# A change to a kernel

A Trainium2 kernel in raw Bass. Each change is traced through the code before it is run; then its result is given, and at the end why.

## The inputs

From the reference program:

~~~python
kernel_name = 'mk_vit_tower_cls_d1_tok_img256_r4_d1f86f'
~~~

The reference program's inputs, by name, type and shape:

~~~text
x: float32 [64, 64, 64, 1]
cls_tok: float32 [1, 1, 64]
L0_tok_p_w: float32 [3, 32]
L0_tok_p_b: float32 [32]
L0_tok_fw1: float32 [4, 32, 32, 12, 12, 2]
L0_tok_fw2: float32 [4, 32, 32, 12, 12, 2]
L0_tok_w_w: float32 [4, 32, 32]
L0_tok_w_b: float32 [4, 32]
L0_tok_bn_g: float32 [4, 32]
L0_tok_bn_b: float32 [4, 32]
L0_tok_q_w: float32 [32, 1]
L0_tok_q_b: float32 [1]
L0_attn_kln_weight: float32 [8, 1, 8]
L0_attn_kln_bias: float32 [8, 1, 8]
L0_attn_vln_weight: float32 [8, 1, 8]
L0_attn_vln_bias: float32 [8, 1, 8]
L0_ffn_router_w: float32 [8, 64]
L0_ffn_w1: float32 [8, 64, 64]
L0_ffn_b1: float32 [8, 64]
L0_ffn_w2: float32 [8, 64, 64]
L0_ffn_b2: float32 [8, 64]
~~~

## The kernel

This version passes the check below. Parts that the changes do not touch are left out, as marked.

~~~python
import numpy as np
import concourse.bass as bass
from concourse import mybir
from contextlib import ExitStack
BATCH, SIDE, CHANNELS, LAYERS = 64, 64, 32, 4
KX_HALF, KY = 12, 12
KX = 2 * KX_HALF
KYH = KY // 2
POSITIONS = SIDE * SIDE
SAMPLES = BATCH * POSITIONS
QUAD = 4
QUADS = BATCH // QUAD
FEATURE_ROWS = 3
PASSES = LAYERS - 1
# ... lines 15 to 19 left out
TOKENS = SIDE + 1
LN_EPS = 1e-5
SLOTS = BATCH // 2 + 1
GRID_LINE = np.linspace(0.0, 1.0, SIDE, dtype=np.float32)
GRID_SPREAD = float(np.mean((GRID_LINE.astype(np.float64) - 0.5) ** 2))
def transform_tables():
    kx = np.concatenate([np.arange(KX_HALF), [-KX_HALF], -np.arange(1, KX_HALF)]).astype(np.float64)
    ky = np.arange(KY, dtype=np.float64)
    pos = np.arange(SIDE, dtype=np.float64)
    ang = 2 * np.pi * np.outer(pos, ky) / SIDE
    fy = np.zeros((2, QUAD, 32, 2, KY, QUAD))
    for half in range(2):
        for j in range(QUAD):
            fy[half, j, :, 0, :, j] = np.cos(ang[half * 32:half * 32 + 32])
            fy[half, j, :, 1, :, j] = -np.sin(ang[half * 32:half * 32 + 32])
    fy = fy.reshape(2, 128, 96).transpose(1, 0, 2)
    fyt = np.zeros((QUAD, 32, 2, 32))
    for half in range(2):
        fyt[:, :, half, 0:KY] = np.cos(ang[half * 32:half * 32 + 32])
        fyt[:, :, half, KY:2 * KY] = -np.sin(ang[half * 32:half * 32 + 32])
    ang = 2 * np.pi * np.outer(pos, kx) / SIDE
    fx = np.zeros((2, SIDE, 2, KX))
    fx[0, :, 0], fx[1, :, 0] = np.cos(ang), np.sin(ang)
    fx[0, :, 1], fx[1, :, 1] = -np.sin(ang), np.cos(ang)
    fx2 = np.zeros((2, 4, 16, 2, 2, 2, 2, KX))
    for tile in range(4):
        for i in range(16):
            h, bb = tile // 2, tile % 2
            g, xx = i // 4, i % 4
            for layout, x in ((0, 16 * tile + i), (1, 16 * g + 8 * h + 4 * bb + xx)):
                for s in range(2):
                    fx2[layout, tile, i, s, :, s] = fx[:, x]
    fx2 = fx2.reshape(2, 128, 192).transpose(1, 0, 2)
    order = (np.arange(4)[:, None] + 4 * np.arange(16)[None, :]).reshape(-1)
    ang = 2 * np.pi * np.outer(kx, pos[order]) / SIDE
    ix = np.zeros((2, KX, 2, SIDE))
    ix[0, :, 0], ix[1, :, 0] = np.cos(ang), -np.sin(ang)
    ix[0, :, 1], ix[1, :, 1] = np.sin(ang), np.cos(ang)
    ix2 = np.zeros((128, 128))
# ... lines 59 to 69 stand in the diff
    grids[1] = GRID_LINE[None, :]
    p = np.arange(128)
    ident = np.eye(128, dtype=np.float32)
    average = (p[:, None] % 32 == p[None, :] % 32).astype(np.float32) / QUAD
    image_of = (p[:, None] // 32 == np.arange(32)[None, :]).astype(np.float32)
    split_rows = (p[:, None] % 64 == np.arange(32)[None, :]).astype(np.float32)
    head = np.arange(64) // HEAD_DIM
    heads = (head[:, None] == head[None, :]).astype(np.float32) / np.float32(TOKENS)
    heads = np.concatenate([heads, heads])
    sign = np.zeros((128, 1), np.float32)
    sign[0:32], sign[32:64] = 0.5, -0.5
    real = (p < 32).astype(np.float32)[:, None]
    ones = np.ones((128, 1), np.float32)
    line = np.tile(GRID_LINE - np.float32(0.5), (128, 1))
    picks = np.tile(np.repeat(np.eye(EXPERTS, dtype=np.float32), 64, axis=1), (3, 1))
    falling = np.tile(np.arange(EXPERTS, 0, -1, dtype=np.float32), (128, 1))
    return (grids.reshape(FEATURE_ROWS, POSITIONS),
            np.ascontiguousarray(np.concatenate([ident, average, image_of, heads, falling, split_rows, sign, real,
                                                 ones, line], axis=1)), picks)
def tower_kernel(nc, images, p_rows, p_cols, mode_w, conv_w, conv_t, layer_cols, q_cols, cls_tok, head_rows,
                 router_t, w1_t, b1_cols, w2_rows, b2_rows, fy_d, fx_d, fyt_d, fx2_d, ix_d, iy_d, grids_d, masks_d,
# ... lines 91 to 97 left out
    dram = lambda name, shape: nc.dram_tensor(name, shape, fp32, kind="Internal").ap()
    maps_d = dram("maps", [PASSES, QUADS, 128, POSITIONS])
    mixed_d = dram("mixed_modes", [2 * KX, KYH, CHANNELS, 2 * BATCH])
    half_d = dram("half_inverse", [KY * 2, 4, 16, BATCH * CHANNELS])
    proj_d = dram("projected_modes", [4, KY * KX_HALF * BATCH])
    line_d = dram("projected_half", [KY * 2, 4, 16, BATCH])
    tok_d = dram("token_maps", [BATCH, 8, 512])
    ctx = ExitStack()
    with ctx:
        def sem(name):
            return ctx.enter_context(nc.semaphore(name))
        def sems(name, n=2):
            return [sem(f"{name}{i}") for i in range(n)]
# ... lines 111 to 117 left out
        ps = ctx.enter_context(nc.psum_tensor("ps", [128, 8, 512], fp32))
        view = lambda at, n: arena[:, at:at + n]
        A_MODES = 0
        A_RING = A_MODES + BATCH * KY * KX_HALF
        A_OUT = A_RING + RING * 768
# ... lines 123 to 137 left out
        gtile = [t.rearrange("p (x n) -> p x n", x=16) for t in xhalf]
# ... lines 139 to 141 left out
        last_modes = view(A_G, KY * 768).rearrange("p (y n) -> p y n", y=KY)
        img = view(A_P, POSITIONS)
        first_map = view(A_OUT, POSITIONS)
        part = view(A_OUT + POSITIONS, 48 * CHANNELS).rearrange("p (k c) -> p k c", c=CHANNELS)
# ... lines 146 to 149 left out
        feats = [inputs_r[:, u * POSITIONS:(u + 1) * POSITIONS] for u in range(2)]
        exphigh, explow = small_r[:, 0:1024], small_r[:, 1024:2048]
        packed = view(A_RING, 2560)
        kx_last = view(A_RING + 2560, 768)
        x_last = view(A_RING, 768)
        g_last = view(A_RING + 3328, 1024).rearrange("p (x b) -> p x b", x=16)
        lines = view(A_RING, 2048)
        stream = [*h_out, *h_in, view(A_MODES, POSITIONS), view(A_MODES + POSITIONS, POSITIONS)]
        top = [A_SMALL]
        def take(n):
            top[0] += n
            return view(top[0] - n, n)
        fy = take(192).rearrange("p (h n) -> p h n", h=2)
        fx = take(48)
# ... lines 164 to 170 stand in the diff
        head_mask, falling, split_rows = masks[:, 288:352], masks[:, 352:360], masks[:, 360:392]
        sign, real, ones, line = masks[:, 392:393], masks[:, 393:394], masks[:, 394:395], masks[:, 395:459]
        conv_all = take(128 * (LAYERS + 1))
        wbd = [conv_all[:, 128 * l:128 * l + 128] for l in range(LAYERS)]
        wbd_t = conv_all[:, 128 * LAYERS:]
        lcols = [take(3) for _ in range(LAYERS)]
        qcols = take(2)
        p0, prow = take(32), take(32)
        pcol = take(4)
        prt = take(128)
        p0c, prc = take(32), take(32)
        sums_x2 = take(64)
        sums_oo, sums_ox = take(KY), take(KY)
        weighed = take(KY)
        gam = take(3)
        gam_all = take(6)
        by_x, by_y, junk_x, junk_y = (take(64) for _ in range(4))
        first_row, junk_row = take(64), take(64)
        cols2 = take(2)
        (x2_sum, m_sum, pair_sum, zero_sum, r1, r2, r3, mean, var, root, inv, t2, t4, qp, q4, qbias, eps_col,
         skip_sum, square_sum, unused, f1, f2, f3, f4) = (take(1) for _ in range(24))
        scale = [take(1) for _ in range(LAYERS)]
        shift = [take(1) for _ in range(LAYERS)]
        placed = take(124)
        mode_q = take(32)
        hrows = take(256)
# ... lines 197 to 199 left out
        layer_in = sem("layer_in")
        tables_in, late_in, zeroed, grids_in = sem("tables_in"), sem("late_in"), sem("zeroed"), sem("grids_in")
        img_turned, part_full, spect_full = sem("img_turned"), sem("part_full"), sem("spect_full")
        part_a, part_v, spect_a, spect_v = sem("part_a"), sem("part_v"), sem("spect_a"), sem("spect_v")
        exp_ready, prt_ready, prod_full, conv_exp = sem("exp_ready"), sem("prt_ready"), sem("prod_full"), sem("conv_exp")
        exp_high, exp_low = sem("exp_high"), sem("exp_low")
        squared, gam_ready, gam_full, gam_read = sem("squared"), sem("gam_ready"), sem("gam_full"), sem("gam_read")
        spread_full_0, spread_ev_0 = sem("first_full"), sems("first_ev")
        first_st = sem("first_st")
        f_in, f_high, f_low = sems("f_in"), sem("f_high"), sem("f_low")
        modes_st = sems("modes_st")
        w_in, signed = sems("w_in", RING), sem("signed")
        mix_full, mix_ev, mix_sq = sem("mix_full"), sem("mix_ev"), sem("mix_sq")
        x2_full, x2_ev = sem("x2_full"), sem("x2_ev")
        mix_st, kx_in = sems("mix_st"), sems("kx_in")
        ix_full, ix_ev, ix_st, ix_head = sem("ix_full"), sems("ix_ev"), sems("ix_st"), sem("ix_head")
        cols_ready, cols_full, var_ready, root_ready = (sem("cols_ready"), sem("cols_full"), sem("var_ready"),
                                                        sem("root_ready"))
        norm_ready = sem("norm_ready")
# ... lines 219 to 224 stand in the diff
        q_ready, q_full, q_read = sem("q_ready"), sem("q_full"), sem("q_read")
        z_ready = sem("z_ready")
        pm_full, pm_ev, pm_st = sem("pm_full"), sem("pm_ev"), sem("pm_st")
        kl_in, xl_full, xl_ev, xl_st, gl_in = sem("kl_in"), sem("xl_full"), sem("xl_ev"), sem("xl_st"), sem("gl_in")
        stream_in, fin_full = sems("stream_in", 6), sem("fin_full")
        bank_full, bank_ev, line_st = sem("bank_full"), sem("bank_ev"), sem("line_st")
        vchain = sem("vchain")
        COLS = SLOTS * DIM
        MAPS = (BATCH // 2) * DIM
        TCOLS = SLOTS * 128
        as_slots = lambda t: t.rearrange("p (s d) -> p s d", d=DIM)
        as_heads = lambda t: t.rearrange("p (g d) -> p g d", d=HEAD_DIM)
        top[0] = A_P
        h0, n1, dev, sq, kk, vk, hsum = (take(COLS) for _ in range(7))
        pick = take(256).bitcast(bf16)
        b2p = [take(DIM // 2).bitcast(bf16) for _ in range(3)]
        assert top[0] <= A_SMALL
        top[0] = 0
        n1t = take(TCOLS)
        hid = [n1t] + [take(TCOLS) for _ in range(EXPERTS // 2 - 1)]
        combt = take(TCOLS // 2).bitcast(bf16)
# ... lines 246 to 266 left out
        tok_in, cls_in = sem("tok_in"), sem("cls_in")
        ln_sum, ln_root = sem("ln_sum"), sem("ln_root")
        n1_ready, kv_ready = sem("n1_ready"), sem("kv_ready")
        n2_ready = sem("n2_ready")
        job_full = sems("job_full")
        job_ev = sems("job_ev")
        n2_high = sem("n2_high")
        parted = sem("parted")
        exp_out = sem("exp_out")
        spread_full, spread_ev = sem("spread_full"), sem("spread_ev")
        split_ready = sem("split_ready")
        out_ready = sem("out_ready")
        stored = sem("stored")
# ... lines 280 to 299 left out
        def sync_late_constants(sp):
            for i in range(2):
                rows = slice(64 * i, 64 * i + 64)
                sp.dma_start(router[rows], router_t).then_inc(tok_in, 16)
                sp.dma_start(w1[rows].rearrange("p (e f) -> p e f", e=EXPERTS), w1_t).then_inc(tok_in, 16)
# ... lines 305 to 324 left out
        def spans(a, n):
            return slice(a, a + n), slice(HEADS * a, HEADS * (a + n))
# ... lines 327 to 336 left out
        def scalar_tokens(act):
            def evac(k, dst, rows, width):
                wait_full(act, k)
                src = ps[0:rows, bank(k):bank(k) + 4, :].rearrange("p b n -> p (b n)")[:, 0:width]
# ... lines 341 to 355 left out
            def gelu(p):
                for i, (at, n) in enumerate(PARTS):
# ... lines 358 to 368 left out
        def tensor_tokens(pe):
            def begin(k):
                pe.wait_ge(job_ev[k % 2], k // 2)
            def cols(k, rows, width):
                return ps[rows, bank(k):bank(k) + 4, :].rearrange("p b n -> p (b n)")[:, 0:width]
            def turn(k, tiles, source, rows):
                begin(k)
                for i, t in enumerate(tiles):
                    last = nc.tensor.transpose(cols(k, rows, 2048)[:, 128 * i:128 * i + 128], source[:, t, :],
# ... lines 378 to 380 left out
            low, high = slice(0, 64), slice(64, 128)
# ... lines 382 to 384 left out
            for k, tiles in zip((J_N1T, J_N1T2, J_N1C), groups):
                turn(k, tiles, as_slots(n1), low)
# ... lines 387 to 391 left out
            for e, k in ((0, J_KV), (1, J_KV2)):
                begin(k)
                rows = slice(64 * e, 64 * e + 64)
                for t in range(BATCH // 2):
                    last = nc.tensor.matmul(cols(k, low, 2048)[:, 64 * t:64 * t + 64], k3[rows, t, :],
                                            v3[rows, t, :], start=True, stop=True)
                last.then_inc(job_full[k % 2], 1)
            for k, tiles in ((J_ATT, groups[0]), (J_ATT2, groups[1])):
                for e in range(2):
# ... lines 401 to 403 left out
                    for i, t in enumerate(tiles):
                        last = nc.tensor.matmul(cols(k, slice(64 * e, 64 * e + 64), 2048)[:, 64 * i:64 * i + 64],
# ... lines 406 to 419 left out
            for i, (k, tiles) in enumerate(zip((J_N2T, J_N2T2, J_N2C), groups)):
                pe.wait_ge(n2_ready, i + 1)
                begin(k)
                for j, t in enumerate(tiles):
                    for rows in (low, high):
                        last = nc.tensor.matmul(cols(k, rows, 2048)[:, 128 * j:128 * j + 128], as_slots(n2)[:, t, :],
# ... lines 426 to 431 left out
            for t in range(SLOTS):
                for i, part in enumerate((rth, rtl)):
                    last = nc.tensor.matmul(cols(J_LOG, slice(0, 128), 264)[:, 8 * t:8 * t + 8],
                                            n2r[:, 128 * t:128 * t + 128], part, start=(i == 0), stop=(i == 1))
            last.then_inc(job_full[J_LOG % 2], 1)
            def up(p):
                for i, (at, n) in enumerate(PARTS):
                    k = J_UP + 3 * p + i
                    begin(k)
                    for j, part in enumerate((w1h, w1l)):
                        for c in range(0, n, 512):
                            w = min(512, n - c)
                            last = nc.tensor.matmul(ps[:, bank(k) + c // 512, 0:w], part[:, 128 * p:128 * p + 128],
# ... lines 445 to 449 left out
            for i, tiles in enumerate(groups):
                turn(J_CT + i, tiles, comb3, slice(0, 24))
            for i in range(3):
                wait_evacuated(pe, J_CT + i)
            def second_layer(k, step, c, width, parts, first, last_one):
                weights, tokens = step
                for i, (at, n) in enumerate(parts):
# ... lines 457 to 464 left out
            for p in range(EXPERTS // 2):
                for j, (at, n) in enumerate(SPREAD):
# ... lines 467 to 475 left out
                    if j < 4:
                        if p == 0:
                            for i, bias in enumerate(biases):
# ... lines 479 to 486 left out
            for i, step in enumerate(biases + experts):
# ... lines 488 to 490 left out
            for c in range(16):
                last = nc.tensor.transpose(cols(J_OUT + 2, slice(0, 128), 2048)[:, 128 * c:128 * c + 128],
# ... lines 493 to 495 left out
            nc.tensor.transpose(cols(J_OUT + 3, slice(0, 128), 64), outt[0:64, 2048:2176], ident[0:64, 0:64])\
                .then_inc(job_full[(J_OUT + 3) % 2], 1)
        def vector_first_norms(dve, link, a, n, k):
            sl, hd = spans(a, n)
            at = slice(DIM * a, DIM * (a + n))
# ... lines 501 to 532 left out
        def vector_chain(dve, links):
# ... lines 534 to 537 left out
            for i, (a, n) in enumerate(NORMED):
# ... lines 539 to 544 left out
            dve.wait_ge(fin_full, QUADS)
# ... lines 546 to 561 left out
            def last_norm(i, a, n):
                x3, d3, q3 = (as_slots(t)[:, a:a + n, :] for t in (h1, dev, sq))
                at = slice(DIM * a, DIM * (a + n))
# ... lines 565 to 589 left out
            for i, (k, (at, n)) in enumerate(zip((J_N2T, J_N2T2, J_N2C), PARTS)):
# ... lines 591 to 643 left out
            for p in range(EXPERTS // 2):
                for j, (at, n) in enumerate(SPREAD):
# ... lines 646 to 654 left out
            for i in range(2):
                here = slice(1024 * i, 1024 * i + 1024)
# ... lines 657 to 661 left out
        def layout(l):
            return l % 2
        SETS = {}
        order = []
        for q in range(QUADS + 1):
            for h in range(2):
                if q < QUADS:
# ... lines 669 to 671 left out
        for i, key in enumerate(order):
# ... lines 673 to 676 left out
        def quad_of(l, q):
            return QUADS * l + q
        def slot_use(l, q):
            return QUADS // 2 * l + q // 2
        def mode_of(l, ky):
            return KY * l + ky
        def stores_before(l):
            return 16 * QUADS * l
        def mix_order(l):
            steps = []
            for p in range(KYH):
                steps += [("mix", 2 * p), ("mix", 2 * p + 1)]
                if p and l < PASSES and p < KYH - 1:
                    steps.append(("inverse", p - 1))
            if l < PASSES:
                steps += [("sums", 0), ("inverse", KYH - 2), ("norm", 0), ("inverse", KYH - 1)]
            else:
                steps += [("sums", 0), ("norm", 0)]
# ... lines 695 to 700 stand in the diff
        block = ctx.enter_context(nc.Block())
        @block.sync
        def _(sp):
            for dst, src in ((img[0:BATCH, :], images), (fy.rearrange("p h n -> p (h n)"), fy_d), (fx, fx_d),
                             (masks, masks_d), (p0, p_rows[0:1, :].broadcast_to([128, 32]))):
                sp.dma_start(dst, src).then_inc(tables_in, 16)
            for j in range(QUAD):
                sp.dma_start(pcol[32 * j:32 * j + 32, :], p_cols).then_inc(tables_in, 16)
            sp.wait_ge(zeroed, 4)
            for row in (BATCH, 96):
                sp.dma_start(img[row:row + FEATURE_ROWS, :], grids_d).then_inc(grids_in, 16)
            sp.dma_start(prow[BATCH:BATCH + FEATURE_ROWS, :], p_rows[1:4, :]).then_inc(grids_in, 16)
            def features(u):
                for row in (0, 64):
# ... lines 715 to 732 left out
            def store_columns(ky, a, b, done):
                sp.dma_start(half_d[2 * ky:2 * ky + 2].rearrange("r x g n -> (r x g) n")[:, a:b],
# ... lines 735 to 746 left out
                    sp.wait_ge(ix_full, 2 * mode_of(l, 2 * (p - 2) + 1) + 2)
                for h in range(2):
                    sp.dma_start(kxin[p % 2][64 * h:64 * h + 48].rearrange("k (o n) -> k o n", o=16),
                                 mixed_d[:, p, 16 * h:16 * h + 16, :]).then_inc(kx_in[p % 2], 16)
            def store_inverse(l, ky):
                for g in range(2):
                    sp.wait_ge(ix_ev[g], mode_of(l, ky) + 1)
                if ky < KY - 1:
                    store_columns(ky, 0, 2048, ix_st[ky % 2])
                else:
                    store_columns(ky, 0, HEAD, ix_head)
            def input_load(l, q, h):
                sp.dma_start(half(h_in[q % 2], h), maps_d[l - 1, q, :, 2048 * h:2048 * h + 2048])\
# ... lines 760 to 766 stand in the diff
                    store_modes(l, p)
# ... lines 768 to 775 stand in the diff
                            store_inverse(l, ky)
                for ky in (KY - 2, KY - 1):
                    store_inverse(l, ky)
                sp.wait_ge(ix_st[0], 16 * KYH * (l + 1))
                sp.wait_ge(ix_st[1], 16 * (KYH * (l + 1) - 1))
                sp.wait_ge(ix_head, 16 * (l + 1))
                g_load(0)
                store_columns(KY - 1, HEAD, 2048, ix_st[1])
                sp.wait_ge(ix_st[1], 16 * KYH * (l + 1))
                g_load(1)
            def layer_pass(l):
                for q in range(QUADS):
                    for h in range(2):
                        for pair in range(2):
                            sp.wait_ge(a_free[pair], set_of(l, "out", q, h) + 1)
                        if l < PASSES - 1 or q < QUADS - 2:
                            sp.dma_start(maps_d[l, q, :, 2048 * h:2048 * h + 2048], half(h_out[q % 2], h))\
# ... lines 793 to 798 stand in the diff
                mix(l)
                layer_pass(l)
            FIRST = (QUADS - 2, QUADS - 1)
            CONSUMED = [*FIRST, *range(QUADS - 2)]
            def stream_load(k):
                sp.dma_start(stream[k % 6], maps_d[PASSES - 1, CONSUMED[k]]).then_inc(stream_in[k % 6], 16)
            for s in range(2):
                sp.wait_ge(map_st[s], stores_before(PASSES) - 32)
            for pair in range(2):
                sp.wait_ge(a_full[pair], PER_PASS * PASSES)
            stream_load(2)
            stream_load(3)
            sp.wait_ge(x2_full, mode_of(LAYERS - 1, KY - 1) + 1)
            stream_load(4)
# ... lines 813 to 815 left out
            for k in range(6, QUADS):
                sp.wait_ge(fin_full, k - 5)
                stream_load(k)
            sp.wait_ge(fin_full, QUADS)
# ... lines 820 to 828 left out
            sync_tokens(sp)
        @block.gpsimd
        def _(pool):
            def weights(l, ky):
                pool.dma_start(ring[ky % RING].rearrange("p k n -> p (k n)"), mode_w[l, ky])\
                    .then_inc(w_in[ky % RING], 16)
            def negate(l, ky):
                pool.wait_ge(w_in[ky % RING], 16 * (KY // RING * l + ky // RING + 1))
                for m in range(2):
                    w = ring[ky % RING][64 * m + 32:64 * m + 64, :, 0:32]
                    nc.gpsimd.tensor_scalar(w, w, -1.0, None, ALU.mult).then_inc(signed, 1)
            pool.wait_ge(zeroed, 3)
            for l in range(LAYERS):
                for j in range(QUAD):
# ... lines 843 to 849 stand in the diff
            for j in range(QUAD):
                pool.dma_start(wbd_t[32 * j:32 * j + 32, 32 * j:32 * j + 32], conv_t).then_inc(layer_in, 16)
            pool.dma_start(hrows.rearrange("p (a d) -> p a d", a=4),
                           head_rows.unsqueeze(0).broadcast_to([128, 4, DIM])).then_inc(late_in, 16)
            for ky in range(RING):
                weights(0, ky)
            for s in range(2):
                pool.wait_ge(spread_ev_0[s], 4)
            for j in range(QUAD):
                for r in range(2):
                    for m in range(2):
                        at = 144 * (2 * r + m)
                        dst = modes_run[64 * m + 32 * r:64 * m + 32 * r + 32, 0:32]\
                            .rearrange("p (q j) t n -> p j q (t n)", j=QUAD)[:, j]
# ... lines 864 to 867 left out
            def place(l, batch):
                pool.wait_ge(xs_ev, 2 * quad_of(l, 4 * batch + 3) + 2)
                if batch == 0:
                    pool.wait_ge(x2_full, mode_of(l, KY - 1) + 1)
# ... lines 872 to 880 left out
            for l in range(LAYERS):
                for ky in range(KY):
                    pool.wait_ge(mix_full, mode_of(l, ky) + 1)
                    if ky + RING < KY:
# ... lines 885 to 887 left out
                    else:
                        if ky + RING == KY:
                            negate(l, KY - 1)
                        if l + 1 < LAYERS:
                            weights(l + 1, ky + RING - KY)
                if l + 1 < LAYERS:
                    for ky in range(RING):
                        negate(l + 1, ky)
                    for batch in range(QUADS // 4):
# ... lines 897 to 900 left out
                               packed[32 * k:32 * k + 4, 0:2048].rearrange("i (b n) -> i b n", n=512))\
                    .then_inc(pm_st, 16)
            pool.wait_ge(pm_ev, 2)
            for k in range(2):
                pool.dma_start(proj_d[:, 8192 + 512 * k:8704 + 512 * k], packed[32 * k:32 * k + 4, 2048:2560])\
                    .then_inc(pm_st, 16)
            pool.wait_ge(pm_st, 16 * 6)
            for i in range(4):
                m, ri = i // 2, i % 2
                row = 24 * ri + 12 * m
                pool.dma_start(kx_last[row:row + 12].rearrange("k (y b) -> k y b", b=BATCH),
                               proj_d[i].rearrange("(y k b) -> k y b", y=KY, k=KX_HALF)).then_inc(kl_in, 16)
            pool.wait_ge(xl_ev, 1)
            pool.dma_start(line_d.rearrange("(y r) x g b -> (r x g) y b", r=2),
# ... lines 915 to 921 stand in the diff
            act.wait_ge(zeroed, 5)
            nc.scalar.activation(inputs[0:BATCH, 0:POSITIONS], img[0:BATCH], ACT.Square, accum_out=square_sum[0:BATCH])\
                .then_inc(squared, 1)
            for h in range(2):
                act.wait_ge(part_full, h + 1)
                for ri in range(2):
                    src = ps[0:64, 2 * h:2 * h + 2, 0:384].rearrange("p b (c n) -> p n b c", c=4)
                    last = nc.scalar.copy(part[64 * ri:64 * ri + 64, :, 16 * h:16 * h + 16:2]
                                          .rearrange("p k (b c) -> p k b c", c=4), src[:, 48 * ri:48 * ri + 48])
                last.then_inc(part_a, 1)
            by_run = spect.rearrange("p (a t y k) -> p t y a k", a=4, t=2, y=KYH)
            def spect_part(copy, h):
                src = ps[:, 4 + h, 0:288].rearrange("p (y t a k) -> p t y a k", t=2, a=4, k=KX_HALF)
                for t in range(2):
# ... lines 936 to 942 left out
            for q in range(0, QUADS, 2):
# ... lines 944 to 952 left out
            def mixed_target(l, ky):
                if l < PASSES:
                    return mixed[ky // 2 % 2].rearrange("p (h k e b) -> p e h k b", h=2, e=2, b=BATCH)[:, ky % 2]
                return last_modes[:, ky].rearrange("p (h k b) -> p h k b", h=2, b=BATCH)
            def mix(l):
                for what, n in mix_order(l):
                    if what == "mix":
                        i = mode_of(l, n)
                        act.wait_ge(mix_full, i + 1)
                        if n >= 4 and l < PASSES:
# ... lines 963 to 965 left out
                        if n == 0 and 0 < l < PASSES:
                            for s in range(2):
                                act.wait_ge(map_st[s], stores_before(l))
                            act.wait_ge(h_turned, 2 * QUADS * l)
# ... lines 970 to 977 left out
                    elif what == "inverse":
# ... lines 979 to 984 left out
                    elif what == "norm":
                        act.wait_ge(var_ready, l + 1)
                        nc.scalar.activation(root, var, ACT.Sqrt, bias=eps_col).then_inc(root_ready, 1)
            def relu(l, q, h):
                if q >= 2:
                    act.wait_ge(map_st[q % 2], 32 * slot_use(l, q))
                    act.wait_ge(h_turned, 2 * quad_of(l, q - 2) + 2)
                for pair in range(2):
                    act.wait_ge(a_full[pair], set_of(l, "out", q, h) + 1)
# ... lines 994 to 996 left out
            def square(l, q, h):
                for pair in range(2):
                    act.wait_ge(a_full[pair], set_of(l, "next", q, h) + 1)
# ... lines 1000 to 1003 left out
            def modes_evac(l, q, b):
# ... lines 1005 to 1007 left out
                act.wait_ge(xs_full, 2 * quad_of(l, q) + b + 1)
# ... lines 1009 to 1011 left out
            for l in range(PASSES):
                mix(l)
                act.wait_ge(norm_ready, l + 1)
                for q in range(QUADS + 1):
                    if q < QUADS:
# ... lines 1017 to 1019 left out
                    if q < QUADS:
# ... lines 1021 to 1033 left out
            for g in range(4):
                act.wait_ge(bank_full, g + 1)
# ... lines 1036 to 1043 left out
        def _(pe):
# ... lines 1045 to 1047 left out
            for h in range(2):
                for d in range(8 * h, 8 * h + 8):
                    for yh in range(2):
                        last = nc.tensor.matmul(ps[:, d // 4, 96 * (d % 4):96 * (d % 4) + 96],
                                                blocks[:, yh, d], fy[:, yh, :], start=(yh == 0), stop=(yh == 1))
# ... lines 1053 to 1055 left out
            for ky in range(KY):
                last = nc.tensor.matmul(ps[:, 4 + ky // 6, 48 * (ky % 6):48 * (ky % 6) + 48],
                                        part[:, 4 * ky:4 * ky + 4, :].rearrange("p j c -> p (j c)"), fx,
# ... lines 1059 to 1074 left out
            for q in range(QUADS):
# ... lines 1076 to 1082 left out
            def mode_products(l, ky):
# ... lines 1084 to 1088 left out
                for turn in range(2):
                    for k in range(6):
                        for m in range(2):
                            bank_k = (turn + m) % 2
                            kk_ = 6 * bank_k + k
                            rows = slice(64 * m, 64 * m + 64)
                            last = nc.tensor.matmul(ps[rows, 2 * s + bank_k, 64 * k:64 * k + 64], w[rows, kk_, :],
                                                    modes[rows, :, t, y, kk_], start=True, stop=True)
                    if turn:
                        last.then_inc(mix_full, 1)
                    elif i:
                        pe.wait_ge(x2_ev, i)
                    for m in range(2):
                        b = (turn + m) % 2
                        rows = slice(64 * m, 64 * m + 64)
                        last = nc.tensor.matmul(ps[rows, 4 + b, 0:384].rearrange("p (k b) -> p b k", b=BATCH),
                                                wbd[l][rows, 64 * m:64 * m + 64],
                                                modes[rows, :, t, y, 6 * b:6 * b + 6],
                                                start=True, stop=True)
                last.then_inc(x2_full, 1)
            def inverse(l, p):
                pe.wait_ge(kx_in[p % 2], 32 * (KYH // 2 * l + p // 2 + 1))
                rows = kxin[p % 2].rearrange("k (o e b) -> k e o b", e=2, b=BATCH)
                for e in range(2):
                    i = mode_of(l, 2 * p + e)
                    for g in range(2):
                        pe.wait_ge(ix_ev[1 - g], i + g)
                        for h in range(2):
                            last = nc.tensor.matmul(ps[:, 6 + h, :], ix[64 * h:64 * h + 48, :],
                                                    rows[64 * h:64 * h + 48, e, :, 32 * g:32 * g + 32], start=True,
# ... lines 1119 to 1123 left out
            def mix(l):
# ... lines 1125 to 1128 left out
                else:
# ... lines 1130 to 1132 left out
                    pe.wait_ge(xs_ev, 2 * QUADS * l)
                for what, n in mix_order(l):
                    if what == "mix":
                        mode_products(l, n)
                    elif what == "inverse":
                        inverse(l, n)
                    elif what == "sums":
                        sums(l)
            def free_pair(l, kind, q, h, pair):
                if SETS[kind, q, h]:
                    pe.wait_ge(a_free[pair], set_of(l, kind, q, h))
                else:
                    pe.wait_ge(mix_sq, mode_of(l, KY - 1) + 1)
            def blocks32(w, source, h, pair, last_one):
                for x in range(4):
                    for r in (2 * pair, 2 * pair + 1):
                        rows = slice(32 * r, 32 * r + 32)
                        at = 2048 * h + 512 * x
                        last = nc.tensor.matmul(ps[32 * x:32 * x + 32, r, :], w[rows, 32 * r:32 * r + 32],
                                                source[rows, at:at + 512], start=True, stop=last_one)
                return last
            def out_set(l, q, h):
# ... lines 1155 to 1157 left out
                if l:
                    for pair in range(2):
                        free_pair(l, "out", q, h, pair)
                        blocks32(wbd[l], h_in[s], h, pair, False)
                else:
                    for pair in range(2):
                        free_pair(l, "out", q, h, pair)
                    if q in (0, 8) and h == 0:
                        pe.wait_ge(exp_low, 1)
                        pe.wait_ge(f_low, q // 8 + 1)
                    for i, w in enumerate((exphigh, explow)):
                        for g in range(4):
                            at = 1024 * g + 512 * h
                            nc.tensor.matmul(ps[:, g, :], w[:, 128 * (q % 8):128 * (q % 8) + 128],
# ... lines 1172 to 1190 stand in the diff
                    blocks32(wbd[l + 1], h_out[q % 2], h, pair, True).then_inc(a_full[pair], 1)
            def y_transform(l, q, yh):
                n = quad_of(l, q)
                pe.wait_ge(h_turned, 2 * n + 2)
                if n:
                    pe.wait_ge(xs_ev, 2 * n)
                    pe.wait_ge(y_turned, 2 * n)
                for x in range(4):
                    for r in range(4):
                        rows = slice(32 * r, 32 * r + 32)
                        here = turned[rows, 2048 * yh:2048 * yh + 2048]
                        if layout(l):
                            src = here.rearrange("p (h j e x c) -> p h e x j c", h=2, j=4, e=2, c=32)[:, x // 2, x % 2]
                        else:
                            src = here.rearrange("p (h g n) -> p g h n", h=2, g=4)[:, x]
                        last = nc.tensor.matmul(ps[32 * x:32 * x + 32, 4 + r, :], fyt[rows, yh, :], src,
# ... lines 1207 to 1209 left out
            def x_transform(l, q, b):
                pe.wait_ge(y_turned, 2 * quad_of(l, q) + 2)
                for y in range(3 * b, 3 * b + 3):
                    for r in range(2):
                        for t in range(2):
                            ky = 2 * y + t
                            at = 64 * (KY * r + ky)
                            last = nc.tensor.matmul(ps[64 * t:64 * t + 64, 4 + b, 96 * (y - 3 * b):96 * (y - 3 * b) + 96],
                                                    spectra[:, at:at + 64], fx2[:, layout(l), r, :], start=(r == 0),
                                                    stop=(r == 1))
                last.then_inc(xs_full, 1)
            for l in range(PASSES):
                mix(l)
                for q in range(QUADS + 1):
                    if q < QUADS:
# ... lines 1225 to 1229 left out
                    if q < QUADS:
# ... lines 1231 to 1252 left out
            CONSUMED = [QUADS - 2, QUADS - 1, *range(QUADS - 2)]
            for k, q in enumerate(CONSUMED):
                if k >= 2:
                    pe.wait_ge(stream_in[k % 6], 16 * ((k - 2) // 6 + 1 if k % 6 >= 2 else k // 6))
                for g in range(4):
                    for h in range(2):
                        at = 2048 * h + 512 * g
                        last = nc.tensor.matmul(ps[64 * h:64 * h + 64, g, :], placed[:, 60 - 4 * q:124 - 4 * q],
                                                stream[k % 6][:, at:at + 512], start=(k == 0), stop=False)
                last.then_inc(fin_full, 1)
                if k == 5:
                    pe.wait_ge(kl_in, 64)
                    pe.wait_ge(pm_ev, 2)
                    for b in range(2):
                        last = nc.tensor.matmul(ps[:, 5 + b, 0:384], ix[0:48, :], kx_last[0:48, 384 * b:384 * b + 384],
# ... lines 1268 to 1280 stand in the diff
            links = [0]
            def link(ins):
                links[0] += 1
                ins.then_inc(vchain, 1)
                dve.wait_ge(vchain, links[0])
            tt, ts, stt = nc.vector.tensor_tensor, nc.vector.tensor_scalar, nc.vector.scalar_tensor_tensor
            ttr = nc.vector.tensor_tensor_reduce
            nc.vector.memset(img[64:128, :], 0.0).then_inc(zeroed, 1)
            nc.vector.memset(prow, 0.0).then_inc(zeroed, 1)
            nc.vector.memset(conv_all, 0.0).then_inc(zeroed, 1)
            nc.vector.memset(prt, 0.0).then_inc(zeroed, 1)
            nc.vector.memset(eps_col, BN_EPS).then_inc(zeroed, 1)
            link(nc.vector.memset(placed, 0.0))
            link(nc.vector.memset(pair_sum, 0.0))
# ... lines 1295 to 1297 left out
            nc.vector.transpose(first_map.rearrange("p (h c x) -> p x h c", h=2, x=SIDE),
                                img.rearrange("p (x h y) -> p x h y", h=2, x=SIDE)).then_inc(img_turned, 1)
# ... lines 1300 to 1306 left out
            for h in range(2):
                dve.wait_ge(part_full, h + 1)
                for ri in range(2):
                    src = ps[64:128, 2 * h:2 * h + 2, 0:384].rearrange("p b (c n) -> p n b c", c=4)
                    last = nc.vector.tensor_copy(part[64 * ri:64 * ri + 64, :, 16 * h + 1:16 * h + 16:2]
                                                 .rearrange("p k (b c) -> p k b c", c=4), src[:, 48 * ri:48 * ri + 48])
                last.then_inc(part_v, 1)
            x3 = img[0:BATCH].rearrange("p (x y) -> p x y", y=SIDE)
# ... lines 1315 to 1340 left out
            for q in range(1, QUADS, 2):
# ... lines 1342 to 1364 left out
            def of_mode(l, ky):
                if l < PASSES:
                    return mixed[ky // 2 % 2].rearrange("p (h k e b) -> p e h k b", h=2, e=2, b=BATCH)[:, ky % 2]
                return last_modes[:, ky].rearrange("p (h k b) -> p h k b", h=2, b=BATCH)
            def mode_sums(l, ky):
# ... lines 1370 to 1373 left out
                if ky == 0:
                    buf = spectra if l < PASSES else turned
# ... lines 1376 to 1399 left out
            def norm_sums(l):
                dve.wait_ge(mix_sq, mode_of(l, KY - 1) + 1)
                dve.wait_ge(x2_ev, mode_of(l, KY - 1) + 1)
# ... lines 1403 to 1405 left out
                link(nc.vector.reduce_sum(r1, weighed[:, 1:KY], AX.X))
# ... lines 1407 to 1427 left out
            def mix(l):
                for what, n in mix_order(l):
# ... lines 1430 to 1433 left out
                    elif what == "inverse":
# ... lines 1435 to 1438 left out
                    elif what == "sums":
# ... lines 1440 to 1442 left out
            def turn_map(l, q, h):
                n = quad_of(l, q)
# ... lines 1445 to 1451 left out
            def turn_spectra(l, q):
                n = quad_of(l, q)
# ... lines 1454 to 1456 left out
                for e in range(2):
                    if layout(l):
# ... lines 1459 to 1464 left out
            for l in range(PASSES):
                mix(l)
                for q in range(QUADS + 1):
                    if q:
                        turn_spectra(l, q - 1)
                    if q < QUADS:
# ... lines 1471 to 1484 left out
INPUTS = ["images", "p_rows", "p_cols", "mode_w", "conv_w", "conv_t", "layer_cols", "q_cols", "cls_tok", "head_rows",
          "router_t", "w1_t", "b1_cols", "w2_rows", "b2_rows", "fy", "fx", "fyt", "fx2", "ix", "iy", "grids", "masks",
          "picks"]
def laid_out(x, cls_tok, L0_tok_p_w, L0_tok_p_b, L0_tok_fw1, L0_tok_fw2, L0_tok_w_w, L0_tok_w_b, L0_tok_bn_g,
# ... lines 1489 to 1491 left out
    p_rows = np.concatenate([a(L0_tok_p_w), a(L0_tok_p_b).reshape(1, -1)])
    falling = [0, *range(KX_HALF - 1, 0, -1)]
    f = np.stack([a(L0_tok_fw1), a(L0_tok_fw2)[:, :, :, falling]])
    f = f.transpose(1, 5, 0, 2, 4, 6, 3)
    mode_w = np.stack([f, f[:, :, :, :, :, ::-1]], axis=3).reshape(LAYERS, KY, 128, KX_HALF * 64)
    cols = np.stack([a(L0_tok_w_b), a(L0_tok_bn_g), a(L0_tok_bn_b)], axis=2)
    layer_cols = np.tile(cols, (1, QUAD, 1))
    q_cols = np.stack([np.tile(a(L0_tok_q_w)[:, 0], QUAD), np.tile(a(L0_tok_q_b), 128)], axis=1)
    head_rows = np.stack([a(v).reshape(-1) for v in
                          (L0_attn_kln_weight, L0_attn_kln_bias, L0_attn_vln_weight, L0_attn_vln_bias)])
    fy, fx, fyt, fx2, ix, iy = transform_tables()
    grids, masks, picks = shape_tables()
    return {
        "images": a(x).reshape(BATCH, POSITIONS), "p_rows": p_rows, "p_cols": p_rows.T, "mode_w": mode_w,
        "conv_w": a(L0_tok_w_w), "conv_t": a(L0_tok_w_w)[LAYERS - 1].T, "layer_cols": layer_cols, "q_cols": q_cols,
        "cls_tok": a(cls_tok).reshape(1, DIM),
        "head_rows": head_rows, "router_t": a(L0_ffn_router_w).T, "w1_t": a(L0_ffn_w1).transpose(1, 0, 2),
        "b1_cols": a(L0_ffn_b1).reshape(EXPERTS // 2, 128).T, "w2_rows": a(L0_ffn_w2).reshape(EXPERTS // 2, 128, DIM)
        .transpose(1, 0, 2), "b2_rows": a(L0_ffn_b2), "fy": fy, "fx": fx, "fyt": fyt, "fx2": fx2, "ix": ix, "iy": iy,
# ... lines 1511 to 1518 left out
        array = np.ascontiguousarray(laid[name])
# ... lines 1520 to 1525 left out
~~~

## The check

Each version is built for the chip and then run in the instruction-level simulator with its race detector on. The run must end, and the outputs must be finite and agree with the reference within bounds. A version can fail by a data race, a semaphore race, a deadlock, NaN or inf, wrong values, a read of memory that it has not written, or a refusal by the build. The simulator fills memory that was never written with NaN and refuses most reads of bytes that still belong to an earlier tile.

## Change 1, to the kernel above

~~~diff
--- before.py
+++ after.py
@@ -59,11 +59,12 @@
     ix2[0:48] = ix2[64:112] = (ix / SIDE).reshape(48, 128)
     ang = 2 * np.pi * np.outer(ky, pos) / SIDE
     weight = np.where(ky == 0, 1.0, 2.0)[:, None] / SIDE
-    iy = np.zeros((4, KY, 2, 4, SIDE))
-    for x in range(4):
-        iy[x, :, 0, x], iy[x, :, 1, x] = weight * np.cos(ang), -weight * np.sin(ang)
+    iy = np.zeros((2, 64, 2, SIDE))
+    for x in range(2):
+        rows = np.stack([weight * np.cos(ang), -weight * np.sin(ang)], axis=1).reshape(2 * KY, SIDE)
+        iy[:, 2 * KY * x:2 * KY * x + 2 * KY, x] = rows
     table = lambda a, rows: np.ascontiguousarray(a.reshape(rows, -1), dtype=np.float32)
-    return (table(fy, 128), table(fx, 128), table(fyt, 128), table(fx2, 128), table(ix2, 128), table(iy, 96))
+    return (table(fy, 128), table(fx, 128), table(fyt, 128), table(fx2, 128), table(ix2, 128), table(iy, 128))
 def shape_tables():
     grids = np.ones((FEATURE_ROWS, SIDE, SIDE), np.float32)
     grids[0] = GRID_LINE[:, None]
@@ -164,7 +165,7 @@
         fyt = take(64).rearrange("p (h n) -> p h n", h=2)
         fx2 = take(384).rearrange("p (l r n) -> p l r n", l=2, r=2)
         ix = take(128)
-        iy = take(256)
+        iy = take(128)
         MASKS = 128 + 128 + 32 + 64 + 8 + 32 + 3 + 64
         masks = take(MASKS)
         ident, average, image_of = masks[:, 0:128], masks[:, 128:256], masks[:, 256:288]
@@ -219,6 +220,7 @@
         ld = [sems("ld_a"), sems("ld_b")]
         g_in = sems("g_in")
         map_st = sems("map_st")
+        turn_done = sem("turn_done")
         a_full, a_free = sems("a_full"), sems("a_free")
         h_turned, y_full, y_turned = sem("h_turned"), sem("y_full"), sem("y_turned")
         xs_full, xs_ev = sem("xs_full"), sem("xs_ev")
@@ -695,6 +697,10 @@
             return steps
         def staged(l, batch):
             return (1 if batch % 2 == 0 else 0) + 2 * l + batch // 2
+        def tile_rows(x):
+            at = 64 * (x // 2) + 24 * (x % 2)
+            return slice(at, at + 24)
+        TURNS = (((0, 0), (1, 1)), ((0, 2), (1, 3)), ((0, 1), (1, 0)), ((0, 3), (1, 2)))
         def inverse_evac(copy, ky, g):
             return copy(xhalf[ky % 2].rearrange("p (g b h o) -> p g h b o", g=2, h=2, o=16)[:, g],
                         ps[:, 6:8, :].rearrange("p h (o b) -> p h b o", o=16))
@@ -760,7 +766,7 @@
                   .then_inc(ld[q % 2][h], 16)
             def g_load(q):
                 for x in range(4):
-                    sp.dma_start(gtile[q % 2][24 * x:24 * x + 24], half_d[:, x, :, 128 * q:128 * q + 128])\
+                    sp.dma_start(gtile[q % 2][tile_rows(x)], half_d[:, x, :, 128 * q:128 * q + 128])\
                       .then_inc(g_in[q % 2], 16)
             def mix(l):
                 for p in range(KYH):
@@ -768,8 +774,6 @@
                     if p == 0 and l:
                         for q in range(2):
                             sp.wait_ge(map_st[q], stores_before(l))
-                            for h in range(2):
-                                input_load(l, q, h)
                     bring_back(l, p)
                     if p:
                         for ky in (2 * p - 2, 2 * p - 1):
@@ -793,6 +797,11 @@
                               .then_inc(map_st[q % 2], 16)
                         if l and q + 2 < QUADS:
                             input_load(l, q + 2, h)
+                        elif l + 1 < PASSES and q + 2 >= QUADS:
+                            if h == 0:
+                                sp.wait_ge(map_st[q % 2], stores_before(l) + 32)
+                            for part in (h,) if l else () if h == 0 else range(2):
+                                input_load(l + 1, q + 2 - QUADS, part)
                     if q + 2 < QUADS:
                         g_load(q + 2)
             for l in range(PASSES):
@@ -843,7 +852,7 @@
                     pool.dma_start(wbd[l][32 * j:32 * j + 32, 32 * j:32 * j + 32], conv_w[l]).then_inc(layer_in, 16)
                 if l == 0:
                     for dst, src in ((fyt.rearrange("p h n -> p (h n)"), fyt_d),
-                                     (fx2.rearrange("p l r n -> p (l r n)"), fx2_d), (ix, ix_d), (iy[0:96, :], iy_d),
+                                     (fx2.rearrange("p l r n -> p (l r n)"), fx2_d), (ix, ix_d), (iy, iy_d),
                                      (qcols, q_cols)):
                         pool.dma_start(dst, src).then_inc(layer_in, 16)
                 pool.dma_start(lcols[l], layer_cols[l]).then_inc(layer_in, 16)
@@ -915,7 +924,7 @@
                            x_last.rearrange("p (y b) -> p y b", b=BATCH)).then_inc(xl_st, 16)
             pool.wait_ge(xl_st, 16)
             for x in range(4):
-                pool.dma_start(g_last[24 * x:24 * x + 24], line_d[:, x]).then_inc(gl_in, 16)
+                pool.dma_start(g_last[tile_rows(x)], line_d[:, x]).then_inc(gl_in, 16)
         @block.scalar
         def _(act):
             act.wait_ge(tables_in, 16 * 9)
@@ -1172,19 +1181,22 @@
                                              feats[q // 8][:, at:at + 512], start=(i == 0), stop=False)
                 if h == 0:
                     pe.wait_ge(g_in[s], 64 * (slot_use(l, q) + 1))
-                for b in range(4):
+                for i, turn in enumerate(TURNS):
+                    if i >= 2:
+                        pe.wait_ge(turn_done, 2 * (2 * quad_of(l, q) + h) + i - 1)
                     for n in range(2):
-                        if layout(l):
-                            for x in range(4):
-                                last = nc.tensor.matmul(ps[32 * x:32 * x + 32, b, 256 * n:256 * n + 256],
-                                                        gtile[s][0:96, 4 * x + 2 * h + n, 32 * b:32 * b + 32],
-                                                        iy[0:96, :], start=False, stop=(n == 1))
-                        else:
-                            last = nc.tensor.matmul(ps[:, b, 256 * n:256 * n + 256],
-                                                    gtile[s][0:96, 4 * b + 2 * h + n, :], iy[0:96, :], start=False,
-                                                    stop=(n == 1))
-                    if b % 2:
-                        last.then_inc(a_full[b // 2], 1)
+                        for half_x, b in turn:
+                            rows = slice(64 * half_x, 64 * half_x + 48)
+                            at = 256 * n + 128 * half_x
+                            if layout(l):
+                                for x in range(4):
+                                    last = nc.tensor.matmul(ps[32 * x:32 * x + 32, b, at:at + 128],
+                                                            gtile[s][rows, 4 * x + 2 * h + n, 32 * b:32 * b + 32],
+                                                            iy[rows, :], start=False, stop=(i >= 2 and n == 1))
+                            else:
+                                last = nc.tensor.matmul(ps[:, b, at:at + 128], gtile[s][rows, 4 * b + 2 * h + n, :],
+                                                        iy[rows, :], start=False, stop=(i >= 2 and n == 1))
+                    last.then_inc(a_full[i - 2] if i >= 2 else turn_done, 1)
             def next_set(l, q, h):
                 for pair in range(2):
                     free_pair(l, "next", q, h, pair)
@@ -1268,13 +1280,18 @@
                                                 start=True, stop=True)
                     last.then_inc(xl_full, 1)
             pe.wait_ge(gl_in, 64)
-            for g in range(4):
-                for h in range(2):
-                    for n in range(2):
-                        last = nc.tensor.matmul(ps[64 * h:64 * h + 64, g, 256 * n:256 * n + 256],
-                                                g_last[0:96, 4 * g + 2 * h + n, :], iy[0:96, :], start=False,
-                                                stop=(n == 1))
-                last.then_inc(bank_full, 1)
+            for i, turn in enumerate(TURNS):
+                if i >= 2:
+                    pe.wait_ge(turn_done, 4 * QUADS * PASSES + i - 1)
+                for n in range(2):
+                    for half_x, g in turn:
+                        rows = slice(64 * half_x, 64 * half_x + 48)
+                        at = 256 * n + 128 * half_x
+                        for h in range(2):
+                            last = nc.tensor.matmul(ps[64 * h:64 * h + 64, g, at:at + 128],
+                                                    g_last[rows, 4 * g + 2 * h + n, :], iy[rows, :], start=False,
+                                                    stop=(i >= 2 and n == 1))
+                last.then_inc(bank_full if i >= 2 else turn_done, 2 if i >= 2 else 1)
             tensor_tokens(pe)
         @block.vector
         def _(dve):
~~~

### Trace

1. Hunks in order.
- `iy` table: (4,KY,2,4,SIDE), 96 rows by 256, becomes (2,64,2,SIDE), 128 by 128.
- `iy = take(256)` becomes `take(128)`.
- New semaphore `turn_done`.
- `tile_rows(x)` and `TURNS` are added.
- `g_load` writes `gtile` at rows 0, 24, 64 and 88.
- The `input_load` calls leave `mix(l)` and move into the tail of `layer_pass(l-1)`, with a `map_st` wait.
- The `iy` load covers all 128 rows.
- `g_last` uses the new rows.
- `out_set` runs four turns of 48-row matmuls on banks 0..3; `a_full` is incremented by turns 2 and 3.
- The final inverse uses the same turns; `bank_full` is incremented by 2, twice.

2. Table values. `rows` stacks cos and -sin on axis 1, giving row 2*ky+r, which is the row order of `half_d` (KY*2). `iy[:, 24x:24x+24, x]` holds it for x=0,1 in both 64-row halves; rows 48..63 are zero. Reshaping gives 128x128, which matches the DMA destination `iy`. The old column of (n,x,y) was 256n+64x+y. The new one is 256n+128*half_x+64*(x%2)+y, with x=2*half_x+x%2. For n=1, x=3 both give 448+y. The mapping is equal.

3. Are unwritten rows read? `g_load` writes 0..47 and 64..111. Matmuls read `slice(64*half_x, 64*half_x+48)`, the same rows. Rows 48..63 and 112..127 are never operands. `g_last` uses the same helper. The new rows 96..111 of `xhalf` were already read by column stores (r x g = 128 rows), and `g_load` comes after `ix_st` and `ix_head`. No stale read appears.

4. `turn_done` values. Each out_set adds 2. At quad 0, h=0: i=2 waits 1, i=3 waits 2. At quad 0, h=1: 3 and 4. At l=2, q=15, h=1: N=2*47+1=95, so the waits are 191 and 192. The final section waits 4*16*3+1=193, then 194. Both increments come from earlier PE instructions, so nothing deadlocks. The last matmul of a turn carries the increment, and the Trainium skill's TensorE page says matmuls complete in program order.

5. Completion signals. Turn 0 writes (half 0, bank 0) and (half 1, bank 1). Turn 2 writes (0,1) and (1,0), so after it banks 0 and 1 are whole: `a_full[0]`. Turn 3 completes banks 2 and 3: `a_full[1]`. There is one increment per pair per set, as before. In the final section `bank_full` goes 0, 2, 4; ScalarE waits `g + 1`. Bank 0 waits 1 and passes at 2; bank 2 waits 3 and passes at 4. All four reads are ordered. Whether an increment of 2 on a matmul is accepted is not settled by printed code; nothing printed forbids it in the builder, and it remains a small risk.

6. Accumulation. `blocks32` uses `start=True` once per bank r and quadrant x over 512 columns, so every bit is set; the later `start=False` matmuls add. In layer 0 `start=(i == 0)` covers 512 columns on 128 partitions. In the last section it is `start=(k == 0)`. The values add correctly.

7. Moved loads, layers 1 to 2. At l=1, q=14, h=0, sync has waited `a_free` for out(14,0), so PE has finished reading half 0 of `h_in[0]`; then `input_load(2,0,0)` writes it. h=1 does the same for half 1. The DRAM source `maps_d[1,0]` needs both of its stores. The wait is `map_st[0] >= 256+32`. Could later stores fill that count? Relu for q=14 already waited 32*(8+7)=480, and sync is behind that relu through `a_free`, so quad 0 has landed.

8. Moved loads, layer 0. `(h,) if l else () if h == 0 else range(2)` gives nothing at h=0 and both halves at h=1. `feats[q // 8]` is read as 1024g+512h, so at q=15 the loads follow the final read of `feats[1]`. At q=14 `h_in[0]` is written while `feats[1]`, `exphigh` and `explow` are still needed by q=15. Which bytes `h_in` shares with them is in left-out lines and cannot be judged. The `ld` counts keep their order.

9. Row tiles against banks. The new matmuls occupy array rows 0..63 or 64..127 instead of the whole array. The PSUM page warns that two TensorE writes from different row tiles of one tiling mode into one bank and quadrant raise the collision error, and that software must synchronise them. Within the turns, bank 0 gets half 0 in turn 0 and half 1 in turn 2, with `turn_done` between. Bank 2 gets turns 1 and 3, also waited for.

10. What comes directly before turn 0 when l>=1? `blocks32(wbd[l], h_in[s], h, pair, False)` writes bank r from array rows 32r..32r+31: bank 1 from rows 32..63, bank 2 from rows 64..95. Then turn 0 writes bank 1 from rows 64..111, and turn 1 writes bank 2 from rows 0..47. These are different row tiles on the same bank and all four quadrants. No wait between covers those `blocks32` matmuls: `pe.wait_ge(g_in[s], ...)` is a DMA semaphore that says nothing of their completion. The old 96-row matmuls spanned all row groups and overlapped every tile.

11. Is there an indirect order? The half 0, bank 0 matmul shares rows 32..63 with the r=1 tile, and half 1 is issued after it, so starting in order makes a real overlap unlikely. Yet that same chain would also order turn 0 before turn 2, where the code pays for a semaphore. For the `blocks32` to turn 0 pair no semaphore exists. At l=0 the preceding writes use full-height weights, so the gap first opens at l=1, q=0, h=0.

12. Does the same gap follow the turns? The next `blocks32` on banks 0..3 waits `a_free` through `free_pair`, after evacuation. The final section follows full-height `placed` matmuls. Neither opens the gap.

13. Weighing. Values, counts, rows and DRAM ordering hold. The exposed place is bank 1 (then bank 2) passing from a 32-row tile to the opposite 64-row tile without a completion wait, at layer 1. A detector that wants a semaphore between row tiles reports a PSUM bank race there; one that follows overlapping tiles in issue order lets it through. The unseen aliasing of `h_in` adds a second possible race. The forecast is a data race, with a real chance of a pass.

Verdict before the run: it fails with a data race (chance of passing: 46 in 100).

### Result

The version passed the check. It also gave the right result on a Trainium2 chip.

## Why change 1 passed

A near version failed with a data race:

~~~text
PsumBankConflict: PSUM bank conflict (core 0): PE WRITE(ps) and the earlier PE WRITE(ps) both use PSUM bank 1, partitions 0-31, and nothing orders them: the earlier instruction is PE instruction #477 and engine PE is only synchronized with PE instructions through #465. PSUM collision: two Tensor Engine matmuls from different row tiles (stationary operands at SBUF partitions 64 and 0, tiling mode 64x128) write the same PSUM bank quadrant (partitions 0-127 and 0-127) without ordering. The PE array runs different row tiles of one tiling mode concurrently; on trn2 this is NRT error 1004 (PSUM_COLLISION) at 4 or more fp32 columns per matmul and silently wrong sums at 1-2 columns.
[cut]
~~~

From that version to this one (the hunks that bear on the fault; one other is left out):

~~~diff
--- before.py
+++ after.py
@@ -221,4 +221,5 @@
         g_in = sems("g_in")
         map_st = sems("map_st")
+        turn_done = sem("turn_done")
         a_full, a_free = sems("a_full"), sems("a_free")
         h_turned, y_full, y_turned = sem("h_turned"), sem("y_full"), sem("y_turned")
@@ -1181,4 +1183,6 @@
                     pe.wait_ge(g_in[s], 64 * (slot_use(l, q) + 1))
                 for i, turn in enumerate(TURNS):
+                    if i >= 2:
+                        pe.wait_ge(turn_done, 2 * (2 * quad_of(l, q) + h) + i - 1)
                     for n in range(2):
                         for half_x, b in turn:
@@ -1189,10 +1193,9 @@
                                     last = nc.tensor.matmul(ps[32 * x:32 * x + 32, b, at:at + 128],
                                                             gtile[s][rows, 4 * x + 2 * h + n, 32 * b:32 * b + 32],
-                                                            iy[rows, :], start=False, stop=(i >= 2))
+                                                            iy[rows, :], start=False, stop=(i >= 2 and n == 1))
                             else:
                                 last = nc.tensor.matmul(ps[:, b, at:at + 128], gtile[s][rows, 4 * b + 2 * h + n, :],
-                                                        iy[rows, :], start=False, stop=(i >= 2))
-                    if i >= 2:
-                        last.then_inc(a_full[i - 2], 1)
+                                                        iy[rows, :], start=False, stop=(i >= 2 and n == 1))
+                    last.then_inc(a_full[i - 2] if i >= 2 else turn_done, 1)
             def next_set(l, q, h):
                 for pair in range(2):
@@ -1279,4 +1282,6 @@
             pe.wait_ge(gl_in, 64)
             for i, turn in enumerate(TURNS):
+                if i >= 2:
+                    pe.wait_ge(turn_done, 4 * QUADS * PASSES + i - 1)
                 for n in range(2):
                     for half_x, g in turn:
@@ -1286,7 +1291,6 @@
                             last = nc.tensor.matmul(ps[64 * h:64 * h + 64, g, at:at + 128],
                                                     g_last[rows, 4 * g + 2 * h + n, :], iy[rows, :], start=False,
-                                                    stop=(i >= 2))
-                if i >= 2:
-                    last.then_inc(bank_full, 2)
+                                                    stop=(i >= 2 and n == 1))
+                last.then_inc(bank_full if i >= 2 else turn_done, 2 if i >= 2 else 1)
             tensor_tokens(pe)
         @block.vector
~~~

The change splits each 96-row contraction into 48-row ones at partitions 0 and 64. Every bank therefore receives writes from both 64-row tiles. Bank 1 gets `(1, 1)` in turn 0 and `(0, 1)` in turn 2.

The deciding rule is in the PSUM page and the message: different row tiles of one tiling mode may not write one bank and quadrant unordered. The line that orders them is `pe.wait_ge(turn_done, 2 * (2 * quad_of(l, q) + h) + i - 1)`. For the first set it waits 1 before turn 2 and 2 before turn 3. The increment rides on the turn's last matmul, and matmuls complete in program order, so it covers the whole turn.

The near version lacked wait and increment. Its message names bank 1, stationary operands at partitions 64 and 0, mode 64x128, and outputs on all 128 partitions. That fits turn 0 against turn 2 in the branch without `layout(l)`, likely in layer 0. PE was synchronized only through #465, before #477. The last section has the same pattern and the wait `4 * QUADS * PASSES + i - 1`; a version lacking only that wait was not run.

The `blocks32` matmuls before turn 0 are in 32-row mode, so the stated rule does not pair them with 64-row tiles. This version passed the check and gave the right result on the chip.

The trace in hindsight. Step 10 went wrong. It set `blocks32(wbd[l], h_in[s], h, pair, False)` against turn 0 as "different row tiles" without comparing tiling modes. `blocks32` takes `slice(32 * r, 32 * r + 32)`, a 32-row mode; the turns take 48 rows, a 64-row mode. The PSUM page limits its measured collision to row tiles "of one tiling mode", and those printed slices would have closed the suspicion.

Step 11 was right to distrust the chain of overlapping rows and in-order starts. Turn 1 reuses both halves between turn 0 and turn 2, so the same argument would cover that pair as well, and the near run shows that the checker does not accept it as order. What step 11 got wrong is that it kept the gap of step 10 open, and step 13 built its forecast of a data race on that gap.

Step 9 had found and closed the real risk, and its values in step 4 recount correctly. The second possible fault, from step 8, concerned `h_in` loads at q=14 overlapping `feats[1]`, `exphigh` or `explow`. The simulator reported no such race in the passing version.

To carry over. When a contraction is split into row tiles, list for each PSUM bank the consecutive writers with their start row and tiling mode. Require a completion wait or an explicit drain between different row tiles of the same mode that write one bank and quadrant, and do not apply that collision rule to a pair in different modes.
